# A change to a kernel

A Trainium2 kernel in Tile for eight cores. Each change is traced through the code before it is run; then its result is given, and at the end why.

## The inputs

From the reference program:

~~~python
kernel_name = 'mk_adaln_d1_jaxref_r8_ce9e51'
~~~

The reference program's inputs, by name, type and shape, before any split over the cores:

~~~text
L0_attn_x: bfloat16 [8, 512, 128]
L0_attn_W_in: bfloat16 [256, 128]
L0_attn_W_state: bfloat16 [128, 128]
L0_attn_W_dt: bfloat16 [128, 128]
L0_attn_b_dt: bfloat16 [128]
L0_attn_A_log: bfloat16 [128]
L0_attn_W_C: bfloat16 [128, 128]
L0_attn_D: bfloat16 [128]
L0_attn_W_out: bfloat16 [128, 128]
L0_ffn_Wq: bfloat16 [128, 128]
L0_ffn_bq: bfloat16 [128]
L0_ffn_Wk: bfloat16 [128, 128]
L0_ffn_bk: bfloat16 [128]
L0_ffn_Wv: bfloat16 [128, 128]
L0_ffn_bv: bfloat16 [128]
L0_ffn_Wo: bfloat16 [128, 128]
L0_ffn_bo: bfloat16 [128]
L0_ffn_Wg: bfloat16 [128, 8]
L0_ffn_bg: bfloat16 [8]
L0_ffn_W1: bfloat16 [8, 128, 512]
L0_ffn_b1: bfloat16 [8, 512]
L0_ffn_W2: bfloat16 [8, 512, 128]
L0_ffn_b2: bfloat16 [8, 128]
L0_ffn_g1: bfloat16 [128]
L0_ffn_be1: bfloat16 [128]
L0_ffn_g2: bfloat16 [128]
L0_ffn_be2: bfloat16 [128]
L0_c: bfloat16 [8, 128]
L0_wmod: bfloat16 [128, 768]
~~~

## The kernel

This version passes the check below.

~~~python
import numpy as np
import ml_dtypes
from concourse import mybir
import concourse.bass as bass
from concourse.libnrt import PhysicalAddress, logical_to_physical_core_id
from concourse.replica_groups import get_dma_mask_from_physical
BF = mybir.dt.bfloat16
F32 = mybir.dt.float32
I32 = mybir.dt.int32
AX = mybir.AxisListType
ACT = mybir.ActivationFunctionType
ALU = mybir.AluOpType
PE_, ACT_, DVE_ = mybir.EngineType.PE, mybir.EngineType.Activation, mybir.EngineType.DVE
PSUM = bass.MemoryType.PSUM
def input_shard_spec():
    all8 = ("core_a", "core_b", "hbm")
    return {"L0_attn_x": (all8, None, None), "L0_c": (all8, None)}
def _consts():
    ident = np.eye(128, dtype=np.float32)
    hm = (np.arange(128)[:, None] % 32 // 8 == np.arange(4)[None, :]).astype(np.float32)
    sw = np.eye(128, dtype=np.float32)[np.arange(128) ^ 4]
    h16 = (np.arange(128)[:, None] // 8 == np.arange(16)[None, :]).astype(np.float32)
    last = (np.arange(128) == 127).astype(np.float32)[:, None]
    c1 = np.eye(128, dtype=np.float32)
    c1[127, :] = -1.0
    c1[:, 127] = 0.0
    c = np.arange(512)
    tok = (c // 256) * 256 + 2 * (c % 128) + (c % 256) // 128
    i = np.arange(128) % 8
    inv = (1.0 / 10000.0 ** (np.arange(0, 8, 2, dtype=np.float32) / 8)).astype(np.float32)
    ang = tok[None, :].astype(np.float32) * inv[i % 4][:, None]
    cos = np.cos(ang)
    sin = np.sin(ang) * np.where(i < 4, -1.0, 1.0)[:, None]
    guard = np.concatenate([h16 @ h16.T, np.ones((128, 128)), h16], axis=1)
    return (
        guard.astype(ml_dtypes.bfloat16),
        np.concatenate([ident, hm, 1.0 - last, last, c1, sw], axis=1).astype(ml_dtypes.bfloat16),
        np.stack([cos, sin], axis=1).reshape(128, 1024).astype(ml_dtypes.bfloat16),
    )
def kernel(tc, ins, outs):
    nc = tc.nc
    out = outs[0]
    I = ins
    EPS = 1e-5
    SAFE = 75.0
    SPMAX = float(np.log(np.expm1(10.0)))
    c_guard, c_small, c_rope = _consts()
    d_guard = nc.inline_tensor(c_guard, name="cst_guard")
    d_small = nc.inline_tensor(c_small, name="cst_small")
    d_rope = nc.inline_tensor(c_rope, name="cst_rope")
    with (
        tc.sbuf_pool(name="w", bufs=1) as wp,
        tc.sbuf_pool(name="pp", bufs=14) as pp,
        tc.sbuf_pool(name="hp", bufs=3) as hp,
        tc.psum_pool(name="big", bufs=3) as big,
        tc.psum_pool(name="av", bufs=1) as avp,
        tc.psum_pool(name="ms", bufs=1) as ms,
    ):
        def W(shape, dt, name):
            return wp.tile(shape, dt, name=name)
        def chain(shape, dt, name, h):
            return (avp, ms)[h].tile(shape, dt, name=name, tag=("av", "m")[h])
        x_sb = W([128, 2, 2, 128], BF, "x_sb")
        xv = I["L0_attn_x"][0].rearrange("(h p t) d -> p h t d", h=2, p=128)
        cs = W([128, 390], BF, "cs")
        win = W([128, 2, 128], BF, "win")
        wraw = W([128, 3, 128], BF, "wraw")
        wout = W([128, 128], BF, "wout")
        wmod = W([128, 768], BF, "wmod")
        rows = [W([3, 128], BF, "rowsA"), W([4, 128], BF, "rowsB"), W([4, 128], BF, "rowsC")]
        ccol = W([128, 1], BF, "ccol")
        nc.sync.dma_start(x_sb[:, 0], xv[:, 0])
        nc.scalar.dma_start(ccol[:], I["L0_c"][:, :].rearrange("o d -> d o"))
        nc.scalar.dma_start(cs[:], d_small[:, :])
        nc.scalar.preload_act_table_set("natural_log_exp_and_others")
        nc.sync.dma_start(wmod[:], I["L0_wmod"][:, :])
        nc.sync.dma_start(wraw[:, 1], I["L0_attn_W_dt"][:, :])
        nc.sync.dma_start(win[:, 0], I["L0_attn_W_in"][0:128, :])
        nc.sync.dma_start(wraw[:, 0], I["L0_attn_W_state"][:, :])
        nc.sync.dma_start(win[:, 1], I["L0_attn_W_in"][128:256, :])
        nc.sync.dma_start(x_sb[:, 1], xv[:, 1])
        RN = [
            ["L0_attn_b_dt", "L0_attn_A_log", "L0_attn_D"],
            ["L0_ffn_bq", "L0_ffn_bk", "L0_ffn_bv", "L0_ffn_bo"],
            ["L0_ffn_g1", "L0_ffn_be1", "L0_ffn_g2", "L0_ffn_be2"],
        ]
        for k in (0, 2, 1):
            tile_, names = rows[k], RN[k]
            for r, nme in enumerate(names):
                nc.gpsimd.dma_start(tile_[r : r + 1, :], I[nme][:].unsqueeze(0))
        nc.sync.dma_start(wraw[:, 2], I["L0_attn_W_C"][:, :])
        nc.sync.dma_start(wout[:], I["L0_attn_W_out"][:, :])
        wqk = W([128, 2, 128], BF, "wqk")
        nc.sync.dma_start(wqk[:, 1], I["L0_ffn_Wk"][:, :])
        nc.sync.dma_start(wqk[:, 0], I["L0_ffn_Wq"][:, :])
        rope = W([128, 2, 512], BF, "rope")
        nc.sync.dma_start(rope[:], d_rope[:, :].rearrange("p (a b) -> p a b", a=2))
        wv = W([128, 128], BF, "wv")
        nc.sync.dma_start(wv[:], I["L0_ffn_Wv"][:, :])
        wo = W([128, 128], BF, "wo")
        nc.sync.dma_start(wo[:], I["L0_ffn_Wo"][:, :])
        wg = W([128, 8], BF, "wg")
        nc.sync.dma_start(wg[:], I["L0_ffn_Wg"][:, :])
        b2 = W([128, 128], BF, "b2")
        b1p = W([128, 8, 512], BF, "b1p")
        bgp = W([128, 8], BF, "bgp")
        nc.gpsimd.memset(b2[:], 0.0)
        nc.gpsimd.memset(bgp[:], 0.0)
        w1 = W([128, 8, 512], BF, "w1")
        w2 = W([128, 8, 4, 128], BF, "w2")
        for q in range(2):
            nc.sync.dma_start(w1[:, 4 * q : 4 * q + 4], I["L0_ffn_W1"][4 * q : 4 * q + 4].rearrange("e d f -> d e f"))
        ident = cs[:, 0:128]
        eps_t = W([128, 1], F32, "eps_t")
        nc.vector.memset(eps_t[:], EPS)
        euler = W([128, 2], F32, "euler")
        nc.gpsimd.memset(euler[:], float(np.e))
        mhalf = W([128, 2], F32, "mhalf")
        nc.vector.memset(mhalf[:], -0.5)
        nc.vector.memset(b1p[:, 0:7], 0.0)
        nc.gpsimd.memset(b1p[:, 7], 0.0)
        def ln_mv(src_aps, nm):
            n = len(src_aps)
            st = W([128, n, 6], F32, nm + "_st")
            mv = W([128, n, 2], F32, nm + "_mv")
            for t, s in enumerate(src_aps):
                nc.vector.bn_stats(st[:, t], s)
            for t in range(n):
                nc.vector.bn_aggr(mv[:, t], st[:, t])
            return mv
        def ln_rstd_act(mv, nm):
            n = mv.shape[1]
            r = W([128, n], F32, nm + "_r")
            lv = W([128, n], F32, nm + "_lv")
            nc.scalar.activation(lv[:], mv[:, :, 1], ACT.Ln, bias=eps_t[:])
            nc.scalar.activation(r[:], lv[:], ACT.Exp, scale=-0.5)
            return r
        def ln_rstd_pool(mv, nm):
            n = mv.shape[1]
            r = W([128, n], F32, nm + "_r")
            lv = W([128, n], F32, nm + "_lv")
            nc.vector.tensor_scalar(lv[:], mv[:, :, 1], EPS, None, ALU.add)
            nc.gpsimd.tensor_tensor(r[:], lv[:], mhalf[:, 0:n], ALU.pow)
            return r
        def ln_stats(src_aps, nm, pool_pow):
            mv = ln_mv(src_aps, nm)
            return mv, (ln_rstd_pool if pool_pow else ln_rstd_act)(mv, nm)
        def clampg(dst, src, n, nm):
            a = W([128, n], F32, nm + "_a")
            nc.vector.scalar_tensor_tensor(a[:], src, -1.0, src, ALU.mult, ALU.max)
            s = W([128, n], F32, nm + "_s")
            nc.vector.tensor_scalar(s[:], src, 0.0, 2.0, ALU.is_ge, ALU.mult)
            nc.vector.tensor_scalar(s[:], s[:], -1.0, None, ALU.add)
            nc.vector.scalar_tensor_tensor(dst, a[:], 0.25, s[:], ALU.max, ALU.mult)
        hT = W([128, 4, 128], BF, "hT")
        h2T = W([128, 4, 128], BF, "h2T")
        qT = W([128, 512], BF, "qT")
        kT = W([128, 512], BF, "kT")
        x2 = W([128, 4, 128], F32, "x2")
        hs = W([128, 512], BF, "hs")
        KM = [W([128, 4, 256], BF, f"KM{h}") for h in range(2)]
        vaug = W([128, 4, 16, 9], BF, "vaug")
        xn = W([128, 4, 128], BF, "xn")
        xn2 = W([128, 4, 128], BF, "xn2")
        sc = W([128, 1], BF, "sc")
        ce = W([128, 2], F32, "ce")
        mod = W([128, 6], F32, "mod")
        ca1 = W([128, 1], F32, "ca1")
        cb1 = W([128, 1], F32, "cb1")
        wT = W([128, 4, 128], BF, "wT")
        A = W([128, 2, 128], BF, "A")
        col = W([128, 11], F32, "col")
        c_bdt, c_alog, c_D, _, _, c_bv, c_bo, c_g1, c_be1, c_g2, c_be2 = [col[:, k : k + 1] for k in range(11)]
        colb = W([128, 3], BF, "colb")
        rt = W([128, 4], F32, "rt")
        nrate = W([128, 1], F32, "nrate")
        hmask = W([128, 6], F32, "hmask")
        woT = W([128, 2, 128], BF, "woT")
        ga = W([128, 1], F32, "ga")
        wos = W([128, 128], BF, "wos")
        wqr = W([128, 2, 128], BF, "wqr")
        MM = W([128, 128], BF, "MM")
        w1p = W([128, 8, 512], BF, "w1p")
        bqr = W([128, 2], F32, "bqr")
        V_ = nc.vector
        S_ = nc.scalar
        T_ = nc.tensor
        def bt(shape, dt, name):
            return big.tile(shape, dt, name=name, tag="b")
        def columns(k):
            n = (3, 4, 4)[k]
            c0 = (0, 3, 7)[k]
            colps = bt([128, n], BF, f"colps{k}")
            T_.transpose(colps[:], rows[k][:], ident[0:n, 0:n])
            V_.tensor_copy(col[:, c0 : c0 + n], colps[:])
            return colps
        def apply_ln(dst, src, mv, r, h):
            for t in range(2):
                V_.tensor_scalar(dst[:, 2 * h + t], src[t], mv[:, t, 0:1], r[:, t : t + 1], ALU.subtract, ALU.mult)
        def transpose2(src, name, h):
            tp = chain([128, 2, 128], BF, f"{name}{h}", h)
            for t in range(2):
                T_.transpose(tp[:, t], src[:, 2 * h + t], ident)
            return tp
        class Half:
            def __init__(self, h):
                self.h = h
                self.sl = slice(256 * h, 256 * h + 256)
            def w(self, nm, dt=F32):
                return W([128, 256], dt, f"{nm}{self.h}")
            def stats1(self):
                self.xs = [x_sb[:, self.h, t] for t in range(2)]
                self.mv = ln_mv(self.xs, f"ln1_{self.h}")
            def rstd1_ln(self):
                self.r = W([128, 2], F32, f"ln1_{self.h}_r")
                self.lv = W([128, 2], F32, f"ln1_{self.h}_lv")
                S_.activation(self.lv[:], self.mv[:, :, 1], ACT.Ln, bias=eps_t[:])
            def rstd1_exp(self):
                S_.activation(self.r[:], self.lv[:], ACT.Exp, scale=-0.5)
            def norm1(self):
                apply_ln(xn, self.xs, self.mv, self.r, self.h)
                self.tp = transpose2(xn, "tp", self.h)
            def modulate1(self):
                dst = hT[:, 2 * self.h : 2 * self.h + 2]
                if self.h == 0:
                    V_.tensor_scalar(dst, self.tp[:], ca1[:], mod[:, 0:1], ALU.mult, ALU.add)
                else:
                    S_.activation(dst, self.tp[:], ACT.Identity, bias=mod[:, 0:1], scale=ca1[:])
                self.pz = bt([128, 4, 256], F32, f"pz{self.h}")
            def mm(self, slot, w_):
                T_.matmul(self.pz[:, slot], lhsT=w_, rhs=hT[:, 2 * self.h : 2 * self.h + 2].rearrange("d t p -> d p t"), start=True, stop=True)
            def xd_(self):
                self.xd = self.w("xd")
                V_.tensor_scalar(self.xd[:], self.pz[:, 0], c_bdt, SPMAX, ALU.add, ALU.min)
            def gs_(self):
                self.gs = self.w("gs", BF)
                V_.tensor_scalar(self.gs[:], self.pz[:, 3], -40.0, None, ALU.max)
            def decay(self, between=None):
                xe = self.w("xe")
                S_.activation(xe[:], self.xd[:], ACT.Exp)
                S_.activation(self.xd[:], xe[:], ACT.Ln, bias=1.0)
                if between:
                    between()
                self.dc = self.w("dc")
                S_.activation(self.dc[:], self.xd[:], ACT.Exp, scale=nrate[:])
            def silu_act(self, k):
                if k == 0:
                    self.sx = [self.w("eg"), self.w("lg"), self.w("sg0", BF)]
                    S_.activation(self.sx[0][:], self.gs[:], ACT.Exp, scale=-1.0)
                elif k == 1:
                    S_.activation(self.sx[1][:], self.sx[0][:], ACT.Ln, bias=1.0)
                else:
                    S_.activation(self.sx[2][:], self.sx[1][:], ACT.Exp, scale=-1.0)
            def silu_mul(self):
                self.sg = self.w("sg", BF)
                V_.tensor_tensor(self.sg[:], self.sx[2][:], self.gs[:], ALU.mult)
            def nb_(self):
                self.nb = self.w("nb")
                V_.scalar_tensor_tensor(self.nb[:], self.dc[:], -1.0, self.pz[:, 2], ALU.add, ALU.mult)
            def scan(self):
                V_.tensor_tensor_scan(hs[:, self.sl], self.dc[:], self.nb[:], 0.0 if self.h == 0 else hs[:, 255:256], ALU.mult, ALU.subtract)
            def py_(self):
                self.py = chain([128, 256], F32, f"py{self.h}", self.h)
                T_.matmul(self.py[:], lhsT=wT[:, 3], rhs=hs[:, self.sl], start=True, stop=True)
            def out_z(self):
                self.z = self.w("z", BF)
                V_.tensor_tensor(self.z[:], self.sg[:], self.py[:], ALU.mult)
            def out_po(self):
                z = self.z
                po = chain([128, 2, 128], F32, f"po{self.h}", self.h)
                zv = z[:].rearrange("d (p t) -> d t p", t=2)
                for t in range(2):
                    T_.matmul(po[:, t], lhsT=hT[:, 2 * self.h + t], rhs=woT[:, 1], start=True, stop=False)
                    T_.matmul(po[:, t], lhsT=zv[:, t], rhs=woT[:, 0], start=False, stop=True)
                self.po = po
            def resid(self):
                h = self.h
                V_.tensor_tensor(x2[:, 2 * h : 2 * h + 2], self.po[:], x_sb[:, h], ALU.add)
                self.x2s = [x2[:, 2 * h + t] for t in range(2)]
                self.mv2 = ln_mv(self.x2s, f"ln2_{h}")
            def rstd2(self):
                self.r2 = (ln_rstd_pool if self.h else ln_rstd_act)(self.mv2, f"ln2_{self.h}")
            def norm2(self):
                h = self.h
                apply_ln(xn2, self.x2s, self.mv2, self.r2, h)
                self.tq = transpose2(xn2, "tq", h)
            def modulate2(self):
                h = self.h
                tq = self.tq
                V_.tensor_scalar(h2T[:, 2 * h : 2 * h + 2], tq[:], cb1[:], mod[:, 3:4], ALU.mult, ALU.add)
            def proj(self, j, pq):
                h2f = h2T[:, 2 * self.h : 2 * self.h + 2].rearrange("p a b -> p (a b)")
                for c, w_ in enumerate((wqk[:, j], wqr[:, j])):
                    T_.matmul(pq[c], lhsT=w_, rhs=h2f, start=True, stop=True)
                setattr(self, f"pq{j}", pq)
                setattr(self, f"e{j}", W([128, 2, 256], BF, f"e{self.h}{j}"))
                setattr(self, f"t{j}", W([128, 2, 256], BF, f"t12{self.h}{j}"))
            def pbias(self, j, c):
                return (col[:, 3 + j : 4 + j], bqr[:, j : j + 1])[c]
            def evac(self, j, c):
                S_.activation(getattr(self, f"e{j}")[:, c], getattr(self, f"pq{j}")[c], ACT.Identity, bias=self.pbias(j, c))
            def turn_sb(self, j, c0, c1):
                V_.tensor_tensor(getattr(self, f"t{j}")[:, c0:c1], getattr(self, f"e{j}")[:, c0:c1], rope[:, c0:c1, self.sl], ALU.mult)
            def turn_ps(self, j, c):
                V_.scalar_tensor_tensor(getattr(self, f"t{j}")[:, c], getattr(self, f"pq{j}")[c], self.pbias(j, c), rope[:, c, self.sl], ALU.add, ALU.mult)
            def turn_sum(self, j):
                t12 = getattr(self, f"t{j}")
                V_.tensor_tensor((qT, kT)[j][:, self.sl], t12[:, 0], t12[:, 1], ALU.add)
            def rotate(self, j):
                for c in range(2):
                    self.turn_ps(j, c)
                self.turn_sum(j)
        H0, H1 = Half(0), Half(1)
        cg = W([128, 272], BF, "cg")
        h16 = W([128, 16], F32, "h16")
        nc.gpsimd.memset(vaug[:], 1.0)
        nc.sync.dma_start(b1p[127:128], I["L0_ffn_b1"][:, :].unsqueeze(0))
        nc.sync.dma_start(b2[0:8, :], I["L0_ffn_b2"][:, :])
        nc.sync.dma_start(bgp[127:128, :], I["L0_ffn_bg"][:].unsqueeze(0))
        nc.sync.dma_start(cg[:], d_guard[:, :])
        for q in range(2):
            nc.sync.dma_start(w2[:, 4 * q : 4 * q + 4], I["L0_ffn_W2"][4 * q : 4 * q + 4].rearrange("e (c p) d -> p e c d", p=128))
        def front():
            H0.stats1()
            S_.activation(ce[:, 0:1], ccol[:], ACT.Exp, scale=-1.0)
            H0.rstd1_ln()
            H0.rstd1_exp()
            V_.tensor_scalar(ce[:, 1:2], ce[:, 0:1], 1.0, None, ALU.add)
            V_.reciprocal(ce[:, 1:2], ce[:, 1:2])
            V_.tensor_tensor(sc[:], ccol[:], ce[:, 1:2], ALU.mult)
            modps = bt([128, 6], F32, "modps")
            for j in range(6):
                T_.matmul(modps[:, j : j + 1], lhsT=wmod[:, 128 * j : 128 * j + 128], rhs=sc[:], start=True, stop=True)
            tps1 = bt([128, 128], BF, "tps1")
            T_.transpose(tps1[:], wraw[:, 1], ident)
            S_.copy(wT[:, 1], tps1[:])
            H0.norm1()
            V_.tensor_copy(mod[:], modps[:])
            V_.tensor_scalar(ca1[:], mod[:, 1:2], 1.0, None, ALU.add)
            H0.modulate1()
            gav = W([128, 2], F32, "gav")
            V_.scalar_tensor_tensor(gav[:, 0:1], mod[:, 2:3], -1.0, mod[:, 2:3], ALU.mult, ALU.max)
            V_.tensor_scalar(gav[:, 1:2], mod[:, 2:3], 0.0, 2.0, ALU.is_ge, ALU.mult)
            aps1 = bt([128, 128], F32, "aps1")
            T_.matmul(aps1[:], lhsT=win[:, 0], rhs=wT[:, 1], start=True, stop=True)
            S_.copy(A[:, 1], aps1[:])
            tps0 = bt([128, 128], BF, "tps0")
            T_.transpose(tps0[:], wraw[:, 0], ident)
            S_.copy(wT[:, 0], tps0[:])
            columns(0)
            V_.tensor_scalar(gav[:, 1:2], gav[:, 1:2], -1.0, None, ALU.add)
            V_.scalar_tensor_tensor(rt[:, 0:1], c_alog, -1.0, c_alog, ALU.mult, ALU.max)
            V_.tensor_scalar(rt[:, 2:3], c_alog, 0.0, 1e-4, ALU.max, ALU.add)
            V_.scalar_tensor_tensor(ga[:], gav[:, 0:1], 0.25, gav[:, 1:2], ALU.max, ALU.mult)
            H0.mm(0, A[:, 1])
            aps0 = bt([128, 128], F32, "aps0")
            T_.matmul(aps0[:], lhsT=win[:, 0], rhs=wT[:, 0], start=True, stop=True)
            S_.activation(rt[:, 1:2], rt[:, 0:1], ACT.Exp, scale=-1.0)
            S_.copy(A[:, 0], aps0[:])
            S_.activation(rt[:, 3:4], rt[:, 1:2], ACT.Ln, bias=1.0)
            tpg = bt([128, 128], BF, "tpg")
            T_.transpose(tpg[:], win[:, 1], ident)
            H0.xd_()
            V_.tensor_copy(wT[:, 2], tpg[:])
            V_.scalar_tensor_tensor(nrate[:], rt[:, 2:3], -1.0, rt[:, 3:4], ALU.mult, ALU.subtract)
            H0.mm(2, A[:, 0])
            H1.stats1()
            H0.decay(H1.rstd1_ln)
            H1.rstd1_exp()
            H0.mm(3, wT[:, 2])
            H0.gs_()
            V_.tensor_copy(hmask[:], cs[:, 128:134])
            tpc = bt([128, 128], BF, "tpc")
            T_.transpose(tpc[:], wraw[:, 2], ident)
            columns(2)
            V_.tensor_scalar(MM[:], cs[:, 134:262], c_g1, None, ALU.mult)
            V_.tensor_copy(wT[:, 3], tpc[:])
            V_.tensor_copy(MM[:, 127:128], c_be1)
            H0.nb_()
            V_.tensor_scalar(wos[:], wout[:], ga[:], None, ALU.mult)
            H0.scan()
            for k in range(3):
                H0.silu_act(k)
            d4 = wqr[:].rearrange("p a (h two f) -> p (a h) two f", two=2, f=4)
            s4 = wqk[:].rearrange("p a (h two f) -> p (a h) two f", two=2, f=4)
            nc.gpsimd.tensor_copy(d4[:, :, 0], s4[:, :, 1])
            nc.gpsimd.tensor_copy(d4[:, :, 1], s4[:, :, 0])
            wops = bt([128, 128], BF, "wops")
            T_.transpose(wops[:], wos[:], ident)
            S_.copy(woT[:, 0], wops[:])
            S_.activation(woT[:, 1], wops[:], ACT.Copy, scale=c_D)
            H0.py_()
            H0.silu_mul()
            H1.norm1()
            H1.modulate1()
            H0.out_z()
            colpsB = columns(1)
            V_.tensor_copy(colb[:], colpsB[:, 0:3])
            H0.out_po()
            V_.tensor_scalar(cb1[:], mod[:, 4:5], 1.0, None, ALU.add)
            H0.resid()
            H1.mm(0, A[:, 1])
            H1.mm(2, A[:, 0])
            H1.mm(3, wT[:, 2])
            bqps = chain([128, 2], F32, "bqps", 1)
            T_.matmul(bqps[:], lhsT=cs[:, 262:390], rhs=colb[:, 0:2], start=True, stop=True)
            wps = [bt([128, 512], F32, "wps"), chain([128, 512], F32, "wps", 1)]
            for e in range(2):
                T_.matmul(wps[e][:], lhsT=MM[:], rhs=w1[:, e], start=True, stop=True)
            H0.rstd2()
            V_.tensor_copy(bqr[:], bqps[:])
            H1.xd_()
            H0.norm2()
            H1.gs_()
            H1.decay()
            H0.modulate2()
            H0.proj(1, [bt([128, 256], F32, f"pk0{c}")[:] for c in range(2)])
            H0.proj(0, [chain([128, 256], F32, f"pq0{c}", c)[:] for c in range(2)])
            H1.nb_()
            V_.tensor_tensor(w1p[:, 0], wps[0][:], b1p[:, 0], ALU.add)
            S_.copy(w1p[:, 1], wps[1][:])
            nc.gpsimd.tensor_tensor(w1p[96:128, 1], w1p[96:128, 1], b1p[96:128, 1], ALU.add)
            H0.evac(1, 0)
            H0.evac(1, 1)
            H0.evac(0, 1)
            H0.turn_ps(0, 0)
            H0.turn_sb(1, 0, 2)
            H0.turn_sb(0, 1, 2)
            H0.turn_sum(1)
            H0.turn_sum(0)
            mask(0, 0)
            for k in range(3):
                H1.silu_act(k)
            H1.scan()
        def front_v(h):
            pv = chain([128, 2, 128], F32, f"pv{h}", 0)
            for t in range(2):
                nc.tensor.matmul(pv[:, t], lhsT=h2T[:, 2 * h + t], rhs=wv[:], start=True, stop=True)
            nc.vector.tensor_copy(vaug[:, 2 * h : 2 * h + 2, :, 0:8], pv[:].rearrange("p t (h d) -> p t h d", d=8))
        SCL = float(1.0 / np.sqrt(8.0))
        def mask(kh, hd):
            nc.vector.tensor_scalar(KM[kh][:, hd], kT[:, 256 * kh : 256 * kh + 256], hmask[:, hd : hd + 1], None, ALU.mult)
        def heads(i):
            return [4 * (2 * (i % 2) + a) + i // 2 for a in range(2)]
        def scores(qh, kh, j, between=None, inside=None):
            S = [big.tile([128, 4, 256], F32, name="s", tag="b") for _ in range(2)]
            order = [(k2, g) for k2 in range(2) for g in range(4)]
            if inside:
                order.sort(key=lambda o: o[1] // 2)
            for n, (k2, g) in enumerate(order):
                if inside and n == 4:
                    inside()
                r = slice(32 * g, 32 * g + 32)
                nc.tensor.matmul(S[g // 2][:, 2 * (g % 2) + k2], lhsT=KM[kh][r, j, 128 * k2 : 128 * k2 + 128], rhs=qT[r, 256 * qh : 256 * qh + 256], start=True, stop=True)
            for b in range(2):
                P[(qh, kh, 2 * j + b)] = expo(S[b])
                if between and b == 0:
                    between()
        def expo(s):
            p = pp.tile([128, 4, 256], BF, name="p", tag="p")
            nc.scalar.activation(p[:], s[:], ACT.Exp, scale=SCL)
            return p
        P = {}
        av = [avp.tile([128, 2, 16, 9], F32, name=f"av{i}", tag="av") for i in range(2)]
        def avmm(qh, i, P):
            for a in range(2):
                for t in range(2):
                    for kt in range(4):
                        nc.tensor.matmul(
                            av[qh][:, t, heads(i)[a]],
                            lhsT=P[kt // 2][:, 2 * a + kt % 2, 128 * t : 128 * t + 128],
                            rhs=vaug[:, kt, heads(i)[a]],
                            start=(kt == 0),
                            stop=(kt == 3),
                        )
        x1T = W([128, 4, 128], BF, "x1T")
        acc = W([128, 4, 128], F32, "acc")
        comb = W([128, 4, 8], F32, "comb")
        ao = W([128, 4, 128], BF, "ao")
        aoT = W([128, 4, 128], BF, "aoT")
        x1n = W([128, 4, 128], BF, "x1n")
        bo2 = W([128, 1], F32, "bo2")
        h2b = W([128, 4, 128], BF, "h2b")
        MT = W([128, 128], BF, "MT")
        wgp = W([128, 8], BF, "wgp")
        G2 = W([128, 128], F32, "G2")
        B2 = W([128, 128], F32, "B2")
        pps = None
        def prep_post():
            nonlocal pps
            pps = chain([128, 137], F32, "pps", 0)
            nc.tensor.matmul(pps[:, 0:128], lhsT=MM[:], rhs=ident, start=True, stop=True)
            nc.tensor.matmul(pps[:, 128:136], lhsT=MM[:], rhs=wg[:], start=True, stop=True)
            nc.tensor.matmul(pps[:, 136:137], lhsT=wo[:], rhs=colb[:, 2:3], start=True, stop=True)
        def prep_post_evac():
            nc.vector.tensor_copy(MT[:], pps[:, 0:128])
            nc.vector.tensor_tensor(wgp[:], pps[:, 128:136], bgp[:], ALU.add)
            nc.vector.tensor_scalar(bo2[:], pps[:, 136:137], c_bo, None, ALU.add)
        def bias_residual(h):
            for t in (2 * h, 2 * h + 1):
                nc.gpsimd.tensor_scalar(h2b[:, t], h2T[:, t], bo2[:], None, ALU.add)
        def prep_w1(*es):
            wps = [chain([128, 512], F32, "wps", k) for k in range(len(es))]
            for w_, e in zip(wps, es):
                nc.tensor.matmul(w_[:], lhsT=MM[:], rhs=w1[:, e], start=True, stop=True)
            for w_, e in zip(wps, es):
                nc.vector.tensor_tensor(w1p[:, e], w_[:], b1p[:, e], ALU.add)
        def prep_w1_in(e, h):
            wps = chain([128, 512], F32, "wps", h)
            nc.tensor.matmul(wps[:], lhsT=MM[:], rhs=w1[:, e], start=True, stop=True)
            nc.vector.tensor_tensor(w1p[:, e], wps[:], b1p[:, e], ALU.add)
        def prep_w1_act(e):
            wps = bt([128, 512], F32, "wps")
            nc.tensor.matmul(wps[:], lhsT=MM[:], rhs=w1[:, e], start=True, stop=True)
            S_.copy(w1p[:, e], wps[:])
            nc.gpsimd.tensor_tensor(w1p[96:128, e], w1p[96:128, e], b1p[96:128, e], ALU.add)
        gbr = W([128, 3, 128], F32, "gbr")
        def tail_rows():
            scb = W([128, 128], BF, "scb")
            nc.gpsimd.tensor_copy(scb[:], sc[:].to_broadcast([128, 128]))
            g2b = W([128, 2, 128], BF, "g2b")
            nc.gpsimd.tensor_copy(g2b[:, 0], c_g2.to_broadcast([128, 128]))
            nc.gpsimd.tensor_copy(g2b[:, 1], c_be2.to_broadcast([128, 128]))
            gbp = avp.tile([128, 3, 128], F32, name="gbp", tag="av")
            nc.tensor.matmul(gbp[:, 0], lhsT=scb[:], rhs=wmod[:, 640:768], start=True, stop=True)
            nc.tensor.matmul(gbp[:, 1], lhsT=g2b[:, 0], rhs=ident, start=True, stop=True)
            nc.tensor.matmul(gbp[:, 2], lhsT=g2b[:, 1], rhs=ident, start=True, stop=True)
            return gbp
        def tail_scale():
            gbc = W([128, 128], F32, "gbc")
            clampg(gbc[:], gbr[:, 0], 128, "gb")
            nc.gpsimd.tensor_tensor(G2[:], gbc[:], gbr[:, 1], ALU.mult)
            nc.gpsimd.tensor_tensor(B2[:], gbc[:], gbr[:, 2], ALU.mult)
            for t in range(4):
                nc.gpsimd.tensor_tensor(x2[:, t], x2[:, t], B2[:], ALU.add)
        cbbs = [W([128, 2, 128], BF, f"cbb{i}") for i in range(2)]
        for c_ in cbbs:
            nc.gpsimd.memset(c_[:], 0.0)
        nsafe = W([1, 1], I32, "nsafe")
        use_tm = W([128, 256], mybir.dt.uint16, "use_tm")
        nc.gpsimd.memset(use_tm[:], 0)
        ao_tm = W([128, 4, 128], BF, "ao_tm")
        nc.gpsimd.memset(ao_tm[:], 0.0)
        sq = W([128, 2, 512], BF, "sq")
        def square(j, h):
            src = (kT, qT)[j][:, 256 * h : 256 * h + 256]
            nc.gpsimd.tensor_tensor(sq[:, j, 256 * h : 256 * h + 256], src, src, ALU.mult)
        def guard():
            nc.gpsimd.tensor_copy(h16[:], cg[:, 256:272])
            nmax = W([128, 2], F32, "nmax")
            for j in range(2):
                nps = ms.tile([128, 512], F32, name=f"nps{j}", tag="m")
                nc.tensor.matmul(nps[:], lhsT=cg[:, 0:128], rhs=sq[:, j], start=True, stop=True)
                nc.vector.reduce_max(nmax[:, j : j + 1], nps[:], axis=AX.X)
                yield
            safe = W([128, 1], F32, "safe")
            nc.vector.tensor_tensor(safe[:], nmax[:, 0:1], nmax[:, 1:2], ALU.mult)
            safeb = W([128, 1], BF, "safeb")
            nc.vector.tensor_scalar(safeb[:], safe[:], 8.0 * SAFE * SAFE, None, ALU.is_le)
            yield
            cps = ms.tile([128, 1], F32, name="cps", tag="m")
            nc.tensor.matmul(cps[:], lhsT=cg[:, 128:256], rhs=safeb[:], start=True, stop=True)
            nc.vector.tensor_copy(nsafe[:], cps[0:1, :])
            yield
            yield nc.values_load(nsafe[0:1, 0:1], min_val=0, max_val=128, skip_runtime_bounds_check_because="a count of the 128 partitions")
        def attention_true_max():
            nc.vector.memset(use_tm[:], 1)
            with tc.For_i(0, 16) as hd:
                kh = W([128, 512], BF, "kh")
                nc.vector.tensor_scalar(kh[:], kT[:], h16[:, bass.ds(hd, 1)], None, ALU.mult)
                vh = W([128, 4, 8], BF, "vh")
                nc.vector.tensor_copy(vh[:], vaug[:, :, bass.ds(hd, 1), 0:8].rearrange("p a o d -> p a (o d)"))
                for qt in range(4):
                    sps = ms.tile([128, 512], F32, name=f"sps{qt}", tag="m")
                    nc.tensor.matmul(sps[:], lhsT=qT[:, 128 * qt : 128 * qt + 128], rhs=kh[:], start=True, stop=True)
                    mx = W([128, 3], F32, f"mx{qt}")
                    nc.vector.reduce_max(mx[:, 0:1], sps[:], axis=AX.X)
                    nc.vector.tensor_scalar(mx[:, 1:2], mx[:, 0:1], -SCL, None, ALU.mult)
                    pr = W([128, 4, 128], BF, f"pr{qt}")
                    nc.scalar.activation(pr[:].rearrange("p a b -> p (a b)"), sps[:], ACT.Exp, scale=SCL, bias=mx[:, 1:2], accum_out=mx[:, 2:3])
                    ptp = ms.tile([128, 4, 128], BF, name=f"ptp{qt}", tag="m")
                    for kt in range(4):
                        nc.tensor.transpose(ptp[:, kt], pr[:, kt], ident)
                    prT = W([128, 4, 128], BF, f"prT{qt}")
                    nc.vector.tensor_copy(prT[:], ptp[:])
                    ops = ms.tile([128, 8], F32, name=f"ops{qt}", tag="m")
                    for kt in range(4):
                        nc.tensor.matmul(ops[:], lhsT=prT[:, kt], rhs=vh[:, kt], start=(kt == 0), stop=(kt == 3))
                    nc.vector.reciprocal(mx[:, 0:1], mx[:, 2:3])
                    nc.vector.tensor_scalar(ao_tm[:, qt].rearrange("p (h d) -> p h d", d=8)[:, bass.ds(hd, 1)].rearrange("p o d -> p (o d)"), ops[:], mx[:, 0:1], None, ALU.mult)
        def normalise(i, between=None):
            t0 = 2 * i
            rec = W([128, 2, 16], F32, f"rec{i}")
            nc.vector.reciprocal(rec[:], av[i][:, :, :, 8])
            if between is not None:
                between()
            nc.vector.tensor_tensor(
                ao[:, t0 : t0 + 2].rearrange("p t (h d) -> p t h d", d=8),
                av[i][:, :, :, 0:8],
                rec[:].unsqueeze(3).to_broadcast([128, 2, 16, 8]),
                ALU.mult,
            )
            nc.vector.copy_predicated(
                ao[:, t0 : t0 + 2].rearrange("p t d -> p (t d)"),
                use_tm[:],
                ao_tm[:, t0 : t0 + 2].rearrange("p t d -> p (t d)"),
            )
        def top2_weights(ls, m8):
            d = W([128, 2], F32, "top_d")
            nc.vector.tensor_tensor(d[:], m8[:, :, 1], m8[:, :, 0], ALU.subtract)
            z = W([128, 2], F32, "top_z")
            nc.gpsimd.tensor_tensor(z[:], euler[:], d[:], ALU.pow)
            first = W([128, 2, 8], F32, "top_first")
            nc.vector.tensor_tensor(first[:], ls[:], m8[:, :, 0:1].to_broadcast([128, 2, 8]), ALU.is_ge)
            mk = W([128, 2, 8], F32, "mk0")
            nc.vector.tensor_tensor(mk[:], ls[:], m8[:, :, 1:2].to_broadcast([128, 2, 8]), ALU.is_ge)
            yield
            yield
            w = W([128, 2, 3], F32, "top_w")
            nc.vector.tensor_scalar(z[:], z[:], 1.0, None, ALU.add)
            nc.vector.reciprocal(w[:, :, 0], z[:])
            nc.vector.tensor_scalar(w[:, :, 1], w[:, :, 0], -1.0, 1.0, ALU.mult, ALU.add)
            nc.vector.tensor_scalar(w[:, :, 2], w[:, :, 0], 2.0, -1.0, ALU.mult, ALU.add)
            nc.vector.tensor_tensor(first[:], first[:], w[:, :, 2:3].to_broadcast([128, 2, 8]), ALU.mult)
            nc.vector.tensor_tensor(first[:], first[:], w[:, :, 1:2].to_broadcast([128, 2, 8]), ALU.add)
            nc.vector.tensor_tensor(comb[:, 0:2], mk[:], first[:], ALU.mult)
        def top2_tanh(ls, m8):
            msum = W([128, 2], F32, "msum1")
            nc.vector.tensor_tensor(msum[:], m8[:, :, 0], m8[:, :, 1], ALU.add)
            mk = W([128, 2, 8], F32, "mk1")
            nc.vector.tensor_tensor(mk[:], ls[:], m8[:, :, 1:2].to_broadcast([128, 2, 8]), ALU.is_ge)
            zz = W([128, 2, 8], F32, "zz1")
            nc.vector.scalar_tensor_tensor(zz[:], ls[:], 2.0, msum[:].unsqueeze(2).to_broadcast([128, 2, 8]), ALU.mult, ALU.subtract)
            yield
            z2 = W([128, 2, 8], F32, "z21")
            nc.scalar.activation(z2[:], zz[:], ACT.Tanh, scale=0.5)
            yield
            nc.vector.tensor_scalar(zz[:], z2[:], 0.5, 0.5, ALU.mult, ALU.add)
            nc.vector.tensor_tensor(comb[:, 2:4], mk[:], zz[:], ALU.mult)
        def post(i):
            t0 = 2 * i
            def pt(shape, dt, name):
                return big.tile(shape, dt, name=name, tag="b") if i else ms.tile(shape, dt, name=name, tag="m")
            tpa = pt([128, 2, 128], BF, name=f"tpa{i}")
            for t in range(2):
                nc.tensor.transpose(tpa[:, t], ao[:, t0 + t], ident)
            nc.vector.tensor_copy(aoT[:, t0 : t0 + 2], tpa[:])
            yield
            ps = pt([128, 2, 128], F32, name=f"ps{i}")
            for t in range(2):
                nc.tensor.matmul(ps[:, t], lhsT=h2b[:, t0 + t], rhs=ident, start=True, stop=False)
                nc.tensor.matmul(ps[:, t], lhsT=aoT[:, t0 + t], rhs=wo[:], start=False, stop=True)
            mv, r = ln_stats([ps[:, t] for t in range(2)], f"ln3_{i}", True)
            yield
            for t in range(2):
                nc.vector.tensor_scalar(x1n[:, t0 + t], ps[:, t], mv[:, t, 0:1], r[:, t : t + 1], ALU.subtract, ALU.mult)
            yield
            tpb = pt([128, 2, 128], BF, name=f"tpb{i}")
            for t in range(2):
                nc.tensor.transpose(tpb[:, t], x1n[:, t0 + t], ident)
            nc.vector.tensor_scalar(x1T[:, t0 : t0 + 2], tpb[:], hmask[:, 4:5], hmask[:, 5:6], ALU.mult, ALU.add)
            yield
            lg = pt([128, 2, 8], F32, name=f"lg{i}")
            for t in range(2):
                nc.tensor.matmul(lg[:, t], lhsT=x1T[:, t0 + t], rhs=wgp[:], start=True, stop=True)
            ls = W([128, 2, 8], F32, f"ls{i}")
            nc.vector.tensor_copy(ls[:], lg[:])
            m8 = W([128, 2, 8], F32, f"m8{i}")
            for t in range(2):
                nc.vector.max(m8[:, t], ls[:, t])
            if i == 0:
                yield from top2_weights(ls, m8)
            else:
                yield from top2_tanh(ls, m8)
            cbb = cbbs[i]
            nc.vector.tensor_copy(cbb[:, :, 0:8], comb[:, t0 : t0 + 2])
            yield
            ctp = pt([128, 2, 128], BF, name=f"ctp{i}")
            for t in range(2):
                nc.tensor.transpose(ctp[:, t], cbb[:, t], ident)
            cT = W([128, 2, 128], BF, f"cT{i}")
            nc.vector.tensor_copy(cT[:], ctp[:])
            yield
            pa = pt([128, 2, 128], F32, name=f"pa{i}")
            for t in range(2):
                nc.tensor.matmul(pa[:, t], lhsT=x1T[:, t0 + t], rhs=MT[:], start=True, stop=False)
                nc.tensor.matmul(pa[:, t], lhsT=cT[:, t], rhs=b2[:], start=False, stop=True)
            if i == 0:
                nc.vector.tensor_copy(acc[:, t0 : t0 + 2], pa[:])
            else:
                nc.vector.tensor_tensor(acc[:, t0 : t0 + 2], acc[:, t0 : t0 + 2], pa[:], ALU.add)
        def moe_up(i, e):
            u = big.tile([128, 4, 256], F32, name="u", tag="b")
            xf = x1T[:, 2 * i : 2 * i + 2].rearrange("p a b -> p (a b)")
            for c in range(4):
                nc.tensor.matmul(u[:, c], lhsT=w1p[:, e, 128 * c : 128 * c + 128], rhs=xf, start=True, stop=True)
            if (i, e) == V[-1]:
                U_last.append(u)
                return last_expert(15)
            hh = hp.tile([128, 4, 256], BF, name="hh", tag="hh")
            nc.scalar.activation(hh[:], u[:], ACT.Gelu)
            return hh
        def down_tiles(m, home):
            i, e = V[m]
            hh = HH.pop(m)
            y = [chain([128, 128], F32, f"yt{m}", home), bt([128, 128], F32, f"yt{m}b")]
            for t in range(2):
                for c in range(4):
                    nc.tensor.matmul(y[t][:], lhsT=hh[:, c, 128 * t : 128 * t + 128], rhs=w2[:, e, c], start=(c == 0), stop=(c == 3))
            for t in range(2):
                tt = 2 * i + t
                nc.vector.scalar_tensor_tensor(acc[:, tt], y[t][:], comb[:, tt, e : e + 1], acc[:, tt], ALU.mult, ALU.add)
        def moe_down(i, e, hh):
            down_acc(i, e, down_mm(i, e, hh))
        def down_mm(i, e, hh):
            y = chain([128, 2, 128], F32, "y", e % 2)
            for t in range(2):
                for c in range(4):
                    nc.tensor.matmul(y[:, t], lhsT=hh[:, c, 128 * t : 128 * t + 128], rhs=w2[:, e, c], start=(c == 0), stop=(c == 3))
            return y
        def down_acc(i, e, y):
            for t in range(2):
                tt = 2 * i + t
                if (i, e) == (1, 0):
                    nc.vector.tensor_scalar(acc[:, tt], y[:, t], comb[:, tt, e : e + 1], None, ALU.mult)
                    continue
                nc.vector.scalar_tensor_tensor(acc[:, tt], y[:, t], comb[:, tt, e : e + 1], acc[:, tt], ALU.mult, ALU.add)
        mine = [W([128, 2, 128], BF, f"mine{i}") for i in range(2)]
        every = W([128, 8, 256], BF, "every")
        GROUPS = ((1,), (2, 3), (4, 5), (6, 7))
        group = [W([128, len(ranks), 256], BF, f"group{g}") for g, ranks in enumerate(GROUPS)]
        fin = W([128, 4, 128], F32, "fin")
        def final(i):
            t0 = 2 * i
            mv, r = ln_stats([acc[:, t0 + t] for t in range(2)], f"ln4_{i}", True)
            yield
            for t in range(2):
                nc.vector.scalar_tensor_tensor(fin[:, t0 + t], acc[:, t0 + t], mv[:, t, 0:1], G2[:], ALU.subtract, ALU.mult)
            yield
            for t in range(2):
                nc.vector.scalar_tensor_tensor(mine[i][:, t], fin[:, t0 + t], r[:, t : t + 1], x2[:, t0 + t], ALU.mult, ALU.add)
        def last_expert(m):
            i, e = V[m]
            u = U_last[0]
            hh = hp.tile([128, 4, 256], BF, name="hh", tag="hh")
            for t in range(2):
                nc.scalar.activation(hh[:, :, 128 * t : 128 * t + 128], u[:, :, 128 * t : 128 * t + 128], ACT.Gelu)
            S_.preload_act_table_set("natural_log_exp_and_others")
            return hh
        def last_down():
            down_tiles(15, 1)
            mv = ln_mv([acc[:, 2 + t] for t in range(2)], "ln4_1")
            r = W([128, 2], F32, "ln4_1_r")
            lv = W([128, 2], F32, "ln4_1_lv")
            for t in range(2):
                S_.activation(lv[:, t : t + 1], mv[:, t, 1:2], ACT.Ln, bias=eps_t[:])
            for t in range(2):
                S_.activation(r[:, t : t + 1], lv[:, t : t + 1], ACT.Exp, scale=-0.5)
            for t in range(2):
                nc.vector.scalar_tensor_tensor(fin[:, 2 + t], acc[:, 2 + t], mv[:, t, 0:1], G2[:], ALU.subtract, ALU.mult)
            for t in range(2):
                nc.vector.scalar_tensor_tensor(mine[1][:, t], fin[:, 2 + t], r[:, t : t + 1], x2[:, 2 + t], ALU.mult, ALU.add)
        U = [(0, 0, j) for j in range(4)] + [(0, 1, j) for j in range(4)] + [(1, kh, j) for j in range(4) for kh in range(2)]
        V = [(i, e) for i in range(2) for e in range(8)]
        HH = {}
        U_last = []
        g_post = [post(0), post(1)]
        g_guard = guard()
        def step(g):
            return next(g, None)
        def av_of(p, b):
            qh, kh, j = U[p]
            if kh == 1:
                i = 2 * j + b
                avmm(qh, i, (P[(qh, 0, i)], P[(qh, 1, i)]))
        def slow_path(n_safe):
            with tc.If(n_safe < 128):
                attention_true_max()
        at = {p: [] for p in range(-1, 40)}
        def k1():
            pk = chain([128, 2, 256], F32, "pk1", 1)
            H1.proj(1, [pk[:, c] for c in range(2)])
        def q1():
            pq = chain([128, 2, 256], F32, "pq1", 1)
            H1.proj(0, [pq[:, c] for c in range(2)])
        gbp = []
        at[0] += [
            lambda: mask(0, 1),
            H1.py_,
            lambda: gbp.append(tail_rows()),
            H1.silu_mul,
            H1.out_z,
            lambda: nc.vector.tensor_copy(gbr[:], gbp[0][:]),
            lambda: square(0, 0),
            lambda: square(1, 0),
        ]
        at[1] += [H1.resid, H1.rstd2, lambda: mask(0, 2), lambda: front_v(0), lambda: mask(0, 3)]
        at[2] += [prep_post, H1.norm2, prep_post_evac, H1.modulate2]
        at[3] += [lambda: H1.rotate(1), lambda: mask(1, 0), lambda: front_v(1), lambda: prep_w1_act(7), lambda: mask(1, 1), q1]
        at[4] += [
            lambda: H1.rotate(0),
            lambda: square(0, 1),
            lambda: square(1, 1),
            lambda: prep_w1(2),
            lambda: mask(1, 2),
            lambda: mask(1, 3),
        ]
        at[6] += [tail_scale, lambda: bias_residual(0), lambda: bias_residual(1)]
        for p in (5, 6, 6, 7):
            at[p].insert(0, lambda: step(g_guard))
        at[8] = [lambda: slow_path(step(g_guard)), lambda: normalise(0)] + at[8]
        def p0():
            step(g_post[0])
        at[9] += [lambda: prep_w1(3, 4)]
        at[10] += [p0]
        at[11] += [lambda: prep_w1_in(5, 1)]
        at[12] += [p0]
        at[13] += [p0]
        pre = {14: p0}
        at[14] += [p0]
        inside = {1: H1.out_po, 3: k1}
        mid = {15: p0}
        at[15] += [lambda: prep_w1_in(6, 1), p0]
        def attention(lo, hi):
            for p in range(lo, hi):
                qh, kh, j = U[p]
                scores(qh, kh, j, mid.get(p), inside.get(p))
                if p in pre:
                    pre[p]()
                if p > 0:
                    av_of(p - 1, 0)
                    av_of(p - 1, 1)
                for fn in at[p]:
                    fn()
        def up(m):
            if m < 16:
                HH[m] = moe_up(*V[m])
        def moe():
            tc.keep_in_program_order(nc.scalar.preload_act_table_set("gelu_and_others"))
            up(0)
            av_of(15, 0)
            up(1)
            av_of(15, 1)
            normalise(1, lambda: step(g_post[0]))
            up(2)
            step(g_post[0])
            for m in range(15):
                if m in (4, 8):
                    y = down_mm(*V[m], HH.pop(m))
                    step(g_post[1])
                    down_acc(*V[m], y)
                elif m >= 13:
                    down_tiles(m, m % 2)
                else:
                    moe_down(*V[m], HH.pop(m))
                if m == 6:
                    step(g_post[1])
                if m in (7, 9, 10):
                    step(g_final)
                if m == 10:
                    exchange_first()
                up(m + 3)
                if m in (0, 1, 2, 5, 10, 11):
                    step(g_post[1])
            last_down()
            store(0)
            to_root()
        g_final = final(0)
        for g in range(4):
            nc.gpsimd.memset(group[g][:], 0.0)
        with tc.collective(replica_groups=[list(range(8))], shared_outs=[every[:], *(g_[:] for g_ in group)], sems=5) as cc:
            def exchange_first():
                cc.remote_dma_broadcast_einops(every[:], mine[0][:].rearrange("p a b -> p (a b)"), remote_sem=cc.sems[0], repeat="R p f -> S p R f")
            def to_root():
                for arm in tc.SwitchCoreId([mybir.EngineType.Pool], n=128):
                    r = arm.logical % 8
                    phys = [logical_to_physical_core_id(arm.logical - r + k, arm.node_id_4) for k in range(8)]
                    masks = [get_dma_mask_from_physical(p, phys[0]) for p in phys]
                    root = PhysicalAddress.from_phys(phys[0])
                    for g, ranks in enumerate(GROUPS):
                        for t in range(2 if r in ranks else 0):
                            cc.remote_dma(
                                group[g][:, ranks.index(r), 128 * t : 128 * t + 128],
                                mine[1][:, t],
                                remote_sem=cc.sems[1 + g],
                                pid=root.pnc,
                                routing_id=root.rid,
                                dma_engine_mask=masks[r],
                            )
                        if r == 0:
                            cc.wait_inc(cc.sems[1 + g], sum(2 * masks[k].bit_count() for k in ranks), acquire=[group[g][:]])
            def store(i):
                ov = out[:, 256 * i : 256 * i + 256].rearrange("r (p t) d -> p r (t d)", t=2)
                if i == 0:
                    cc.wait_inc(cc.sems[0], 16, acquire=[every[:]])
                    for q in range(2):
                        nc.sync.dma_start(ov[:, 4 * q : 4 * q + 4], every[:, 4 * q : 4 * q + 4])
                else:
                    nc.scalar.dma_start(ov[:, 0], mine[1][:].rearrange("p a b -> p (a b)"))
                    for g, eng in ((0, nc.sync), (1, nc.scalar), (2, nc.sync), (3, nc.sync)):
                        ranks = GROUPS[g]
                        eng.dma_start(ov[:, ranks[0] : ranks[-1] + 1], group[g][:])
            with tc.manual_schedule(engines={PE_, ACT_, DVE_, mybir.EngineType.Pool}):
                front()
                attention(0, 16)
                moe()
            store(1)
~~~

## The check

Each version is built for the chip and then run in the instruction-level simulator with its race detector on. The run must end, and the outputs must be finite and agree with the reference within bounds. A version can fail by a data race, a semaphore race, a deadlock, NaN or inf, wrong values, a read of memory that it has not written, or a refusal by the build. The simulator fills memory that was never written with NaN and refuses most reads of bytes that still belong to an earlier tile. Tile gives a tile its slot at its first write; tiles of one tag take their slots in the order in which the code first writes them, while other ready work may be reordered; a deadlock over slots is found when the kernel is built.

## Change 1, to the kernel above

~~~diff
--- before.py
+++ after.py
@@ -787,14 +787,14 @@
         at[0] += [
             lambda: mask(0, 1),
             H1.py_,
-            lambda: gbp.append(tail_rows()),
             H1.silu_mul,
             H1.out_z,
-            lambda: nc.vector.tensor_copy(gbr[:], gbp[0][:]),
+            lambda: mask(0, 2),
+            lambda: mask(0, 3),
             lambda: square(0, 0),
             lambda: square(1, 0),
         ]
-        at[1] += [H1.resid, H1.rstd2, lambda: mask(0, 2), lambda: front_v(0), lambda: mask(0, 3)]
+        at[1] += [H1.resid, H1.rstd2, lambda: front_v(0)]
         at[2] += [prep_post, H1.norm2, prep_post_evac, H1.modulate2]
         at[3] += [lambda: H1.rotate(1), lambda: mask(1, 0), lambda: front_v(1), lambda: prep_w1_act(7), lambda: mask(1, 1), q1]
         at[4] += [
@@ -805,6 +805,7 @@
             lambda: mask(1, 2),
             lambda: mask(1, 3),
         ]
+        at[2] += [lambda: gbp.append(tail_rows()), lambda: nc.vector.tensor_copy(gbr[:], gbp[0][:])]
         at[6] += [tail_scale, lambda: bias_residual(0), lambda: bias_residual(1)]
         for p in (5, 6, 6, 7):
             at[p].insert(0, lambda: step(g_guard))
~~~

### Trace

1. The diff, in order.
- at[0] loses `gbp.append(tail_rows())` and the copy into `gbr`. It gains `mask(0, 2)` and `mask(0, 3)` after `H1.out_z`: `KM[0][:, 2]`, `KM[0][:, 3]`, `kT[:, 0:256]`, `hmask`.
- at[1] loses those two masks and keeps `resid`, `rstd2` and `front_v(0)`.
- at[2] gains `tail_rows` and the `gbr` copy at its end: tag "av" (one slot, one bank), `scb`, `g2b`, `gbr`.

2. Mask sources. `mask(0, 2)` reads `kT[:, 0:256]`, written by `H0.turn_sum(1)` in `front()`, and `hmask[:, 2:3]`, written there by `V_.tensor_copy(hmask[:], cs[:, 128:134])`. Both come before at[0] on the vector engine. H1's `turn_sum` writes only columns 256 to 511. Both inputs therefore exist.

3. Mask readers. `KM[0][:, 2]` is first read by `scores(0, 0, 2)` at p=2, and slot 3 at p=3. Both writes move earlier, p=0 instead of p=1. Is a `KM[0]` slot still being read when overwritten? Each slot of `KM[0]` is written once, and qh=1 reuses the values unchanged. There is no old reader.

4. List construction. `at[2] +=` runs after at[2] was filled, so its order is `prep_post, H1.norm2, prep_post_evac, H1.modulate2, tail_rows, copy`. `gbp = []` stands above, and the append precedes the `gbp[0]` read within the list. The later `insert(0, ...)` loop touches 5, 6, 6 and 7 only, so at[2] stays as listed.

5. Order on tag "av". After front's `pq00`, the tag formerly ran gbp, pv0, pps, pv1. It now runs pv0 (p=1), pps (p=2), gbp (p=2), pv1 (p=3), then the first `wps` of `prep_w1(2)` (p=4). `av[0]` is first written by `av_of(4, 0)` at p=5, since `U[4]` is (0, 1, 0). So does gbp land among the `av[0]` accumulations? It does not: it is copied out in at[2], three trips before.

6. Slot cycles. pv0 needs `pq00` released; its reader is `H0.turn_ps(0, 0)` in `front()`, earlier on the vector queue. pps needs the pv0 copy into `vaug`, in at[1]. gbp needs the three reads in `prep_post_evac`, which sit before `modulate2` on the vector queue. The vector engine reaches them after `H1.norm2`, which needs `r2` from Pool; `modulate2` then needs the tq1 transposes, which precede gbp on the tensor queue. pv1 needs the `gbr` copy, which needs the gbp matmuls, all earlier in program order. Every wait points backwards, so no cycle forms.

7. Pool queue. Its order is now `square(0,0)`, `square(1,0)`, H1's pow, then the `scb` and `g2b` copies. The squares read `kT` and `qT` columns 0:256 from `front()`. The pow waits for `lv` from `rstd2`, whose chain goes through `resid` to `H1.out_po`, issued inside p=1's scores. `out_po` needs `z` from at[0], which no longer depends on gbp. None of these waits on the later copies.

8. `tail_rows` operands. `sc`, `c_g2` and `c_be2` are written in `front()` (`columns(2)`), `wmod` is loaded by DMA, and `ident` is in `cs`. The Pool copies touch SBUF only, which agrees with the Trainium skill's PSUM page saying GpSimd cannot access PSUM. The vector engine evacuates gbp.

9. PSUM content. gbp is 3 × 128 × 4 = 1536 bytes, inside a 2 KiB bank, with three single matmuls, each start and stop, on disjoint columns. The Trainium skill's PSUM page says a starting matmul clears bits, not data, so the finished columns survive. In the same bank pps is finished and read before gbp starts, and slot release orders the two.

10. Late readers of `gbr`. `tail_scale` is in at[6]: `clampg(gbc[:], gbr[:, 0], ...)` and the Pool products for `G2` and `B2`. The copy is at p=2. `x2[:, 2:4]`, which `tail_scale` updates, was written by `H1.resid` in at[1] and read by `norm2` in at[2]. That order is untouched.

11. Tags "m" and "b". `tail_rows` uses neither. The "m" order of py1, po1, tq1, pk1 stays. The probability tiles in `pp` and their releases by `av_of` are also unmoved, so ACT meets no new wait that points forward.

12. Weighing: no fault was found. The riskiest new access is gbp taking the single "av" slot between pps and pv1; `prep_post_evac` ahead of it and `nc.vector.tensor_copy(gbr[:], gbp[0][:])` ahead of `front_v(1)` close it. The same arithmetic runs in another order, and a pass is the forecast.

Verdict before the run: it passes the check (chance of passing: 95 in 100).

### Result

The version passed the check.

## Why change 1 passed

A near version deadlocked:

~~~text
concourse.bass_interp.DeadlockException: Deadlock detected!
Tile gbp_654 (needed by I-655, InstMatmult from kernel.py::525) is waiting for a slot of tag 'av' of pool 'av' (bufs=1); all of that tag's slots are held by av0_212.
If the tiles on a line above must be live at the same time, raise bufs= for their tag or give some of them another tag.
Core 0, ins I-656, InstMatmult from kernel.py::526 deadlocked waiting for instruction I-655, InstMatmult from kernel.py::525 to start in instruction I-656
Core 0, ins I-657, InstMatmult from kernel.py::527 deadlocked waiting for instruction I-655, InstMatmult from kernel.py::525 to start in instruction I-657
[cut]
~~~

From that version to this one:

~~~diff
--- before.py
+++ after.py
@@ -806,5 +806,5 @@
             lambda: mask(1, 3),
         ]
-        at[5] += [lambda: gbp.append(tail_rows()), lambda: nc.vector.tensor_copy(gbr[:], gbp[0][:])]
+        at[2] += [lambda: gbp.append(tail_rows()), lambda: nc.vector.tensor_copy(gbr[:], gbp[0][:])]
         at[6] += [tail_scale, lambda: bias_residual(0), lambda: bias_residual(1)]
         for p in (5, 6, 6, 7):
~~~

The weak point is the tag "av", which has one slot (`bufs=1`). Its tiles take the slot in code order, and `av[0]` keeps it from the first `avmm` until `normalise(0)` in at[8] has read it.

Here `tail_rows` runs in at[2]. The slot passes from pv0 to pps, then gbp, pv1 and the `wps` of `prep_w1(2)`. Only at p=5 does `av_of(4, 0)` first write `av[0]`, since `U[4]` is (0, 1, 0). The line that keeps this right is `at[2] += [lambda: gbp.append(tail_rows()), ...]`: its `gbr` copy frees the slot three trips before `av[0]` needs it.

The near version differs only in `at[5]`. In `attention`, `av_of(p - 1, ...)` runs before `for fn in at[p]`, so at p=5 `av[0]` already held the slot. The message says so: gbp waits for tag 'av', "all of that tag's slots are held by av0_212". Under `tc.manual_schedule` the later `avmm` matmuls of p=6 to 8 stand behind gbp's on the tensor queue, and `normalise(0)` needs them before it can release the slot. gbp therefore waits for work queued behind it. That cycle is read from the code; the printed part of the message names the holder and I-656 and I-657 stuck behind I-655.

On a chip. No chip run of this version is shown, and a pass in the simulator leaves that open.

The trace in hindsight. The forecast was right. Step 5 decided it: it listed the order on "av" and placed the first write of `av[0]` at p=5, after the `gbr` copy. It asked about gbp landing among the accumulations rather than about the slot being held; step 6 then closed the slot cycles.

Step 7 is false in one clause: `z`, "which no longer depends on gbp". It never did. `out_z` multiplies `sg` by `py1`, a tile of tag "m" whose matmul was issued before `tail_rows`, and `out_z` stood ahead of the `gbr` copy on the vector queue. What the old place did put behind gbp's matmuls was `H1.out_po`, on the tensor queue.

The pass bears out step 6, which found no slot cycle: the build found none either.

To carry over. When a tile that borrows a one-slot tag is moved within a manually scheduled loop, find the trip in which the long-lived accumulator of that tag is first written, count calls that run before that trip's list, and check that the borrower is written and read out before it or only after its release.
